# A change to a kernel

A Trainium2 kernel in Tile for eight cores. Each change is traced through the code before it is run; then its result is given, and at the end why.

## The inputs

From the reference program:

~~~python
kernel_name = 'mk_audio_tower_d1_tok_audfeat768_r4_e9f6dd'
~~~

The reference program's inputs, by name, type and shape, before any split over the cores:

~~~text
x: bfloat16 [8, 1024, 192]
L0_tok_w: bfloat16 [192, 1]
L0_tok_b: bfloat16 [1]
L0_attn_Wq: bfloat16 [4, 192, 192]
L0_attn_bq: bfloat16 [4, 192]
L0_attn_Wk: bfloat16 [4, 192, 192]
L0_attn_bk: bfloat16 [4, 192]
L0_attn_Wv: bfloat16 [4, 192, 192]
L0_attn_bv: bfloat16 [4, 192]
L0_attn_Wc: bfloat16 [4, 192, 192]
L0_attn_bc: bfloat16 [4, 192]
L0_attn_Wo: bfloat16 [4, 192, 192]
L0_attn_bo: bfloat16 [4, 192]
L0_attn_g1: bfloat16 [4, 192]
L0_attn_b1: bfloat16 [4, 192]
L0_attn_Wi: bfloat16 [4, 192, 768]
L0_attn_bi: bfloat16 [4, 768]
L0_attn_Wo2: bfloat16 [4, 768, 192]
L0_attn_bo2: bfloat16 [4, 192]
L0_attn_g2: bfloat16 [4, 192]
L0_attn_b2: bfloat16 [4, 192]
L0_ffn_enc_w: bfloat16 [192, 64]
L0_ffn_enc_b: bfloat16 [64]
L0_ffn_sw_w: bfloat16 [64, 8]
L0_ffn_sw_b: bfloat16 [8]
L0_ffn_w1: bfloat16 [8, 192, 64]
L0_ffn_b1: bfloat16 [8, 64]
L0_ffn_w2: bfloat16 [8, 64, 192]
L0_ffn_b2: bfloat16 [8, 192]
~~~

## The kernel

This version passes the check below. Lines that stand in the diff are not repeated here, as marked.

~~~python
import math
from concourse import bass, mybir
import concourse.tile as tile
F32 = mybir.dt.float32
BF = mybir.dt.bfloat16
HF = mybir.dt.float16
I32 = mybir.dt.int32
AF = mybir.ActivationFunctionType
ALU = mybir.AluOpType
AX = mybir.AxisListType
L, H, D, DH, F = 4, 12, 192, 16, 768
NTOK, S = 1024, 717
NB = 6
# ... lines 14 to 20 stand in the diff
class K:
    def __init__(self, tc, ins, outs):
        self.tc, self.nc, self.ins, self.outs = tc, tc.nc, ins, outs
    def mm(self, out, lhsT, rhs, start, stop):
        self.nc.tensor.matmul(out, lhsT=lhsT, rhs=rhs, start=start, stop=stop)
    def tr_(self, out, in_, ident):
        self.nc.tensor.transpose(out, in_, ident)
    def st(self, shape, dt, name):
        return self.cp.tile(shape, dt, name=name)
    def t_bank(self):
        return self.pp.tile([128, 512], F32, tag="t", bufs=2, name="t_ps")
    def s_bank(self):
        return self.pp.tile([128, 2, 512], F32, tag="s", bufs=2, name="s_ps")
# ... lines 34 to 67 stand in the diff
        self.w_b = self.sp.tile([128, D], BF, name="w_b")
        nc.scalar.dma_start(out=self.w_b[:], in_=ins["L0_tok_w"][:, 0].partition_broadcast(128))
# ... lines 70 to 82 stand in the diff
                                fill=-0.5, base=0, channel_multiplier=1)
        self.m8 = st([128, 8, 8], F32, "m8")
        nc.gpsimd.memset(self.m8[:], 1.0)
        nc.gpsimd.affine_select(out=self.m8[:], in_=self.m8[:], pattern=[[1, 8], [-1, 8]], compare_op=ALU.is_gt,
                                fill=0.0, base=0, channel_multiplier=0)
        self.iota = self.sp.tile([128, 768], HF, name="iota")
        nc.gpsimd.iota(self.iota[:], pattern=[[1, 768]], base=0, channel_multiplier=0, allow_small_or_imprecise_dtypes=True)
        self.mhalf = st([128, 3], F32, "mhalf")
        nc.gpsimd.memset(self.mhalf[:], -0.5)
# ... lines 92 to 98 stand in the diff
        z.memset(self.RX[:], 0.0)
        z.tensor_copy(self.RX[64:128, 128:192], self.idf[64:128, 64:128])
        pv = st([64, 128], BF, "pvrows")
        pw = st([32, 128], BF, "pwrows")
        nc.vector.memset(pv[:], 0.0)
        nc.vector.memset(pw[:], 0.0)
        dma(pv[0:24, :], ins["L0_attn_bi"][:, :].rearrange("l (k p) -> (l k) p", p=128))
        for i, nm in enumerate(("g1", "b1", "g2", "b2")):
            a = ins["L0_attn_" + nm]
            dma(pv[24 + 4 * i:28 + 4 * i, :], a[:, 0:128])
            dma(pw[4 * i:4 * i + 4, 64:128], a[:, 128:192])
        dma(pv[40:44, :], ins["L0_ffn_b1"][:, :].rearrange("(c e) r -> c (e r)", e=2))
        dma(pw[16:17, 0:64], ins["L0_ffn_enc_b"][:].unsqueeze(0))
        self.pvrows, self.pwrows = pv, pw
        self.encA = st([128, 64], BF, "encA")
        self.encB = st([128, 64], BF, "encB")
        z.memset(self.encB[0:64], 0.0)
        dma(self.encA[:], ins["L0_ffn_enc_w"][0:128, :])
        dma(self.encB[64:128], ins["L0_ffn_enc_w"][128:192, :])
        self.sw = st([65, 8], BF, "sw")
        dma(self.sw[0:64, :], ins["L0_ffn_sw_w"][:, :])
        dma(self.sw[64:65, :], ins["L0_ffn_sw_b"][:].unsqueeze(0))
        self.w1A = st([128, 8, 64], BF, "w1A")
        self.w1B = st([128, 8, 64], BF, "w1B")
        z.memset(self.w1B[0:64], 0.0)
        w1 = ins["L0_ffn_w1"]
        dma(self.w1A[:], w1[:, 0:128, :].rearrange("e d r -> d e r"))
        dma(self.w1B[64:128], w1[:, 128:192, :].rearrange("e d r -> d e r"))
        self.w2 = st([128, 4, D], BF, "w2")
        dma(self.w2[:], ins["L0_ffn_w2"][:, :, :].rearrange("(c e) r d -> (e r) c d", e=2))
        self.b2 = st([8, D], BF, "b2")
        dma(self.b2[:], ins["L0_ffn_b2"][:, :])
        z = nc.gpsimd
        self.xT = [(st([128, QS], HF, f"xTA{h}"), st([128, QS], HF, f"xTB{h}")) for h in range(2)]
        self.aT = [(st([128, QS], HF, "aTA"), st([128, QS], HF, "aTB"))] * 2
        self.cxT = [(st([128, QS], HF, "cxTA"), st([128, QS], HF, "cxTB"))] * 2
        self.hT = [st([128, 6, QS], HF, "hT")] * 2
        for A, B in (self.xT[0], self.xT[1], self.aT[0]):
            z.memset(A[:, 320:], 0.0)
            z.memset(B[:], 0.0)
            z.memset(B[0:1, :], 1.0)
        z.memset(self.cxT[0][0][:, 320:], 0.0)
        z.memset(self.cxT[0][1][:], 0.0)
# ... lines 142 to 151 stand in the diff
        for p in range(2):
            for h in range(2 - p):
                z.memset(self.V[p][h][:, :, :, 16:17], 2.0)
# ... lines 155 to 171 stand in the diff
    def e_tiles(self):
        st = lambda sh, dt, nm: self.ep.tile(sh, dt, name=nm)
        z = self.nc.gpsimd
        self.E2AA = [st([128, 3, 2, QS], BF, f"E2AA{i}") for i in range(HP)]
        self.E1AA = [st([128, 2, 768], HF, f"E1AA{i}") for i in range(HP)]
        self.ET = [st([128, 12, 128], HF, f"ET{i}") for i in range(2)]
        self.E1AB = [st([128, 3, 2, QS], HF, f"E1AB{i}") for i in range(HP)]
        self.G = [st([128, 3, 2, QS], BF, f"G{i}") for i in range(4)]
        self.E2BA = self.E2AB = [self.G[0], self.G[2]]
        self.E2BB = [self.G[1], self.G[3]]
        self.E1BB = [st([128, 2, 768], HF, f"E1BB{i}") for i in range(2)]
        for t in self.E1AB + self.G:
            z.memset(t[:, :, :, 332:], 1.0)
        for t in self.E1BB:
            z.memset(t[:], 1.0)
    def e1tba(self, i):
        return self.G[2 * i + 1][:].bitcast(HF).rearrange("p r h (l k) -> p (r h l) k", l=3)
    def consts2(self):
# ... lines 190 to 196 stand in the diff
                                fill=0.0, base=0, channel_multiplier=-64)
        nc.gpsimd.affine_select(out=self.sel[:], in_=self.sel[:], pattern=[[-1, 512]], compare_op=ALU.is_ge,
                                fill=0.0, base=63, channel_multiplier=64)
        tr = self.tr_bank(BF)
        self.tr_(tr[:, 0:64], self.pvrows[:, :], self.idb[0:64, 0:64])
        self.tr_(tr[:, 64:96], self.pwrows[:, :], self.idb[0:32, 0:32])
        self.pc = self.st([128, 64], F32, "pc")
        self.pd = self.st([128, 32], F32, "pd")
        nc.vector.tensor_copy(self.pc[:], tr[:, 0:64])
        nc.vector.tensor_copy(self.pd[:], tr[:, 64:96])
    def select(self):
        nc, wp = self.nc, self.sp
        prod = wp.tile([128, 8, D], F32, name="prod", bufs=1)
        s = wp.tile([128, 8], F32, name="s", bufs=1)
        for j0 in (0, 4):
            nc.vector.tensor_tensor(prod[:, j0:j0 + 4], self.x_sb[:, j0:j0 + 4],
                                    self.w_b[:].unsqueeze(1).broadcast_to([128, 4, D]), op=ALU.mult)
            nc.vector.tensor_reduce(s[:, j0:j0 + 4], prod[:, j0:j0 + 4], axis=AX.X, op=ALU.add)
        nc.vector.tensor_scalar(s[:], s[:], self.tokb[:], None, op0=ALU.add)
        ns = wp.tile([128, 8], F32, name="ns", bufs=1)
        nc.vector.tensor_scalar(ns[:], s[:], -1.0, None, op0=ALU.mult)
        sB = wp.tile([128, 8, 128], F32, name="sB", bufs=1)
        nc.vector.tensor_copy(sB[:], s[:].unsqueeze(2).broadcast_to([128, 8, 128]))
        srow = self.s_bank()
# ... lines 221 to 233 stand in the diff
                                s[:].unsqueeze(1).broadcast_to([128, 8, 8]), op=ALU.is_equal)
        nc.vector.tensor_tensor(eq[:], eq[:], self.m8[:], op=ALU.mult)
        cr = wp.tile([128, 8], F32, name="cr", bufs=1)
        nc.vector.tensor_reduce(cr[:], eq[:], axis=AX.X, op=ALU.add)
        nc.vector.tensor_tensor(TC[:], TC[:], cr[:], op=ALU.add)
        rank = wp.tile([128, 8], F32, name="rank", bufs=1)
        nc.vector.tensor_scalar(SS[:], SS[:], 0.5, 512.0, op0=ALU.mult, op1=ALU.add)
        nc.vector.tensor_tensor(rank[:], SS[:], TC[:], op=ALU.add)
        oh = wp.tile([128, 8, 768], BF, name="oh", bufs=1)
        for j in range(8):
            nc.vector.tensor_scalar(oh[:, j], self.iota[:], rank[:, j:j + 1], None, op0=ALU.is_equal)
        for half in range(2):
            ys = [self.t_bank(), self.t_bank()]
            for lb in range(3):
                y = ys[lb // 2][:, (lb % 2) * D:(lb % 2 + 1) * D]
                b = half * 3 + lb
                for j in range(8):
                    self.mm(y, oh[:, j, b * 128:(b + 1) * 128], self.x_sb[:, j], j == 0, j == 7)
            hn = self.h_nat[:, half * 3:half * 3 + 3]
            nc.vector.tensor_copy(hn[:, 0:2], ys[0][:, 0:2 * D].rearrange("p (a d) -> p a d", a=2))
            nc.vector.tensor_copy(hn[:, 2], ys[1][:, 0:D])
            yv = [hn[:, 0], hn[:, 1], hn[:, 2]]
            self.ln_T(yv, half, 1e-5, None, self.xT[half])
    def ln_T(self, ys, half, eps, gb, dst):
        nc, wp = self.nc, self.wp
        n = HW[half]
        st6 = wp.tile([128, 3, 6], F32, name="st6", bufs=2)
        mv = wp.tile([128, 3, 2], F32, name="mv", bufs=2)
        for lb in range(3):
            nc.vector.bn_stats(st6[:, lb], ys[lb])
        for lb in range(3):
            nc.vector.bn_aggr(mv[:, lb], st6[:, lb])
        rstd = wp.tile([128, 3], F32, name="rstd", bufs=2)
        nc.gpsimd.tensor_scalar(rstd[:], mv[:, :, 1], eps, None, op0=ALU.add)
        nc.gpsimd.tensor_tensor(rstd[:], rstd[:], self.mhalf[:], op=ALU.pow)
        z = wp.tile([128, 3, D], HF, name="z16", bufs=2)
        for lb in range(3):
            nc.vector.tensor_scalar(z[:, lb], ys[lb], mv[:, lb, 0:1], rstd[:, lb:lb + 1],
                                    op0=ALU.subtract, op1=ALU.mult)
        self.toT(z, half, gb, dst)
    def toT(self, z, half, gb, dst):
        nc = self.nc
        n = HW[half]
        tr = self.tr_bank(HF)
        for lb in range(3):
            nr = ROWS[half * 3 + lb]
            self.tr_(tr[:, lb * 128:lb * 128 + nr], z[0:nr, lb, 0:128], self.idh[0:nr, 0:nr])
            self.tr_(tr[:, 384 + lb * 128:384 + lb * 128 + nr], z[0:nr, lb, 64:192], self.idh[0:nr, 0:nr])
        if gb is None:
            nc.vector.tensor_copy(dst[0][:, 0:n], tr[:, 0:n])
            nc.vector.tensor_copy(dst[1][64:128, 0:n], tr[64:128, 384:384 + n])
        else:
            l, gi = gb
            a, b = 24 + 4 * gi + l, 28 + 4 * gi + l
            nc.vector.tensor_scalar(dst[0][:, 0:n], tr[:, 0:n], self.pc[:, a:a + 1], self.pc[:, b:b + 1],
                                    op0=ALU.mult, op1=ALU.add)
            a, b = 4 * gi + l, 4 * gi + 4 + l
# ... lines 291 to 373 stand in the diff
        p, n = l % 2, HW[qh]
        for rl in range(3):
            s = self.s_bank()
            for hh in range(2):
# ... lines 378 to 384 stand in the diff
        if kh != qh:
            for rl in range(3):
                s = self.s_bank()
                for hh in range(2):
                    g, a = self.hsl(hp, hh)
                    self.mm(s[:, hh, 0:n], self.cT[p][kh][:, g, rl * 128:rl * 128 + 128],
                            self.cM[:, g, a, 0:n], True, True)
                self.nc.scalar.activation(dst[:, rl, :, 0:n], s[:, :, 0:n], AF.Exp, scale=-1.0)
                yield
            return
        s = self.s_bank()
        for hh in range(2):
            g, a = self.hsl(hp, hh)
            self.mm(s[:, hh, 0:n], self.cT[p][kh][:, g, 0:128], self.cM[:, g, a, 0:n], True, True)
        self.nc.scalar.activation(dst[:, :, 0:n], s[:, :, 0:n], AF.Exp, scale=-1.0)
        yield
        s = self.s_bank()
        for hh in range(2):
            g, a = self.hsl(hp, hh)
            self.mm(s[:, hh, 0:256], self.cT[p][kh][:, g, 128:256], self.cM[:, g, a, 128:384], True, True)
            self.mm(s[:, hh, 256:n], self.cT[p][kh][:, g, 256:384], self.cM[:, g, a, 256:n], True, True)
        self.nc.scalar.activation(dst[:, :, QS:QS + n], s[:, :, 0:n], AF.Exp, scale=-1.0)
        yield
    def sym(self, src, dst, nblk):
        self.nc.sync.dma_start_transpose(out=dst, in_=src)
    def pv(self, l, hp, qh):
        nc, p = self.nc, l % 2
        acc = self.pp.tile([128, 512], F32, tag="pv", bufs=1, name="pv_ps")
        av = acc[:, 0:204].rearrange("p (h l m d) -> p h l m d", h=2, l=3, m=2)
        i2 = hp % 2
        for hh in range(2):
            h = 2 * hp + hh
            for lb in range(3):
                cs = slice(lb * 128, lb * 128 + 128)
                for m in range(2):
                    ops = []
                    for r in range(NB):
                        kh, rl = r // 3, r % 3
                        kr = ROWS[r]
                        if m == 1:
                            e = ((self.E2AA[hp], self.E2AB[i2]), (self.E2BA[i2], self.E2BB[i2]))[kh][qh][0:kr, rl, hh, cs]
                        elif kh == qh:
                            if rl <= lb:
                                src = (self.E1AA[hp], self.E1BB[i2])[qh]
                                o = (0, 384, 640)[rl] + (lb - rl) * 128
                                e = src[0:kr, hh, o:o + 128]
                            else:
                                src = self.ET[i2]
                                e = src[0:kr, hh * 6 + {(1, 0): 1, (2, 0): 2, (2, 1): 4}[(rl, lb)]]
                        elif kh == 0:
                            e = self.E1AB[hp][0:kr, rl, hh, cs]
# ... lines 436 to 446 stand in the diff
        nc.vector.tensor_tensor(cm[:].rearrange("p h l m d -> p (h l m) d"), af[:, :, 0:DH],
                                rec.unsqueeze(2).broadcast_to([128, 12, DH]), op=ALU.mult)
        o = self.ctx[qh][:, :, 2 * hp * DH:(2 * hp + 2) * DH].rearrange("p l (h d) -> p h l d", h=2)
        nc.vector.tensor_tensor(o, cm[:, :, :, 0], cm[:, :, :, 1], op=ALU.add)
    def tail(self, l, half):
        nc, wp = self.nc, self.wp
        n = HW[half]
        cA, cB = self.cxT[half]
        self.toT(self.ctx[half], half, None, (cA, cB))
        yield
        xA, xB = self.xT[half]
        aA, aB = self.aT[half]
        ts = [self.t_bank(), self.t_bank()]
# ... lines 460 to 487 stand in the diff
    def moe(self, half):
        nc, wp = self.nc, self.wp
        n = HW[half]
        xA, xB = self.xT[half]
        tA, tB = self.aT[half]
        ts = [self.t_bank(), self.t_bank()]
        ys = [ts[lb // 2][:, (lb % 2) * D:(lb % 2 + 1) * D] for lb in range(3)]
        for lb in range(3):
            cs = slice(lb * 128, lb * 128 + 128)
            self.mm(ys[lb], self.idb[:], self.h_nat[:, half * 3 + lb], True, False)
            self.mm(ys[lb][:, 0:128], xA[:, cs], self.idb[:], False, False)
            self.mm(ys[lb], xB[:, cs], self.RX[:], False, True)
        h2 = self.E2AA[half][:].rearrange("p a b c -> p (a b c)")[:, 0:6 * D].bitcast(F32).rearrange("p (a d) -> p a d", a=3)
        yield from self.pad(4)
        nc.scalar.activation(h2[:, 0:2].rearrange("p a d -> p (a d)"), ts[0][:, 0:2 * D], AF.Copy)
        nc.scalar.activation(h2[:, 2], ts[1][:, 0:D], AF.Copy)
        self.ln_T([h2[:, lb] for lb in range(3)], half, 1e-5, None, (tA, tB))
        yield from self.pad(4)
        t = self.t_bank()
        self.mm(t[0:64, 0:n], self.encA[:], tA[:, 0:n], True, False)
        self.mm(t[0:64, 0:n], self.encB[:], tB[:, 0:n], False, True)
        e1 = self.E1AA[2 + half][:].rearrange("p a b -> p (a b)")
        eT = e1[0:65, 0:QS]
        nc.gpsimd.memset(eT[64:65, :], 1.0)
        nc.gpsimd.memset(eT[0:64, 320:], 0.0)
        nc.vector.tensor_scalar(eT[0:64, 0:n], t[0:64, 0:n], self.pd[0:64, 16:17], None, op0=ALU.add)
        t = self.t_bank()
        for lb in range(3):
            self.mm(t[:, lb * 8:lb * 8 + 8], eT[:, lb * 128:lb * 128 + 128], self.sw[:], True, True)
        lg = wp.tile([128, 3, 8], F32, name="lg", bufs=2)
        nc.vector.tensor_copy(lg[:].rearrange("p a e -> p (a e)"), t[:, 0:24])
        mx = wp.tile([128, 3], F32, name="mx", bufs=2)
        nc.vector.tensor_reduce(mx[:], lg[:], axis=AX.X, op=ALU.max)
        df = wp.tile([128, 3, 8], F32, name="df", bufs=2)
        mxb = mx[:].unsqueeze(2).broadcast_to([128, 3, 8])
        nc.vector.tensor_tensor(df[:], lg[:], mxb, op=ALU.subtract)
        ex = wp.tile([128, 3, 8], F32, name="ex", bufs=2)
        yield from self.pad(6)
        nc.scalar.activation(ex[:].rearrange("p a e -> p (a e)"), df[:].rearrange("p a e -> p (a e)"), AF.Exp)
        sm = wp.tile([128, 3], F32, name="sm", bufs=2)
        nc.vector.tensor_reduce(sm[:], ex[:], axis=AX.X, op=ALU.add)
        nc.vector.reciprocal(sm[:], sm[:])
        ix = wp.tile([128, 3, 8], F32, name="ix", bufs=2)
        nc.vector.tensor_scalar(ix[:], df[:], 0.0, 100.0, op0=ALU.is_lt, op1=ALU.mult)
        nc.vector.tensor_tensor(ix[:], ix[:], self.iota8[:], op=ALU.add)
        mi = wp.tile([128, 3], F32, name="mi", bufs=2)
        nc.vector.tensor_reduce(mi[:], ix[:], axis=AX.X, op=ALU.min)
        nc.vector.tensor_tensor(ix[:], ix[:], mi[:].unsqueeze(2).broadcast_to([128, 3, 8]), op=ALU.is_equal)
        gt = wp.tile([128, 3, 8], HF, name="gt", bufs=2)
        nc.vector.tensor_tensor(gt[:], ix[:], sm[:].unsqueeze(2).broadcast_to([128, 3, 8]), op=ALU.mult)
        tr = self.tr_bank(HF)
        for lb in range(3):
            self.tr_(tr[0:8, lb * 128:lb * 128 + 128], gt[:, lb], self.idh[:])
        gT = e1[0:8, QS:2 * QS]
        nc.vector.tensor_copy(gT, tr[0:8, 0:QS])
        yield from self.pad(6)
        hg = self.E1AA[half][:].rearrange("p a (b c) -> p (a b) c", b=2)
        nc.gpsimd.memset(hg[:, :, 320:], 0.0)
        for c in range(4):
            t = self.t_bank()
            self.mm(t[:, 0:n], self.w1A[:, 2 * c:2 * c + 2].rearrange("p e r -> p (e r)"), tA[:, 0:n], True, False)
            self.mm(t[:, 0:n], self.w1B[:, 2 * c:2 * c + 2].rearrange("p e r -> p (e r)"), tB[:, 0:n], False, True)
            h1 = e1[:, (2 + c % 2) * QS:(3 + c % 2) * QS]
            nc.scalar.activation(h1[:, 0:n], t[:, 0:n], AF.Gelu, bias=self.pc[:, 40 + c:41 + c])
            t = self.t_bank()
            self.mm(t[:, 0:n], self.sel[:, c * 128:c * 128 + 128], gT[:, 0:n], True, True)
            nc.vector.tensor_tensor(hg[:, c, 0:n], h1[:, 0:n], t[:, 0:n], op=ALU.mult)
        ts = [self.t_bank(), self.t_bank()]
        ys = [ts[lb // 2][:, (lb % 2) * D:(lb % 2 + 1) * D] for lb in range(3)]
        for lb in range(3):
            cs = slice(lb * 128, lb * 128 + 128)
            self.mm(ys[lb], gT[:, cs], self.b2[:], True, False)
            for c in range(4):
                self.mm(ys[lb], hg[:, c, cs], self.w2[:, c], False, c == 3)
        yield
        on = self.out_nat[:, half * 3:half * 3 + 3]
        nc.vector.tensor_tensor(on[:, 0:2].rearrange("p a d -> p (a d)"), ts[0][:, 0:2 * D],
                                h2[:, 0:2].rearrange("p a d -> p (a d)"), op=ALU.add)
# ... lines 566 to 579 stand in the diff
                        for _ in self.qkvc(0, half):
                            pass
                    for l in range(L):
                        self.layer(l)
                    self.bg_flush()
            self.gather()
    def pad(self, n):
        for _ in range(n):
            yield
    def fill(self, gen):
        for _ in gen:
            self.bg_step()
    def bg_step(self):
        self.tick += 1
        while self.bg:
            try:
                w = next(self.bg[0])
            except StopIteration:
                self.bg.pop(0)
                continue
            break
    def bg_flush(self):
        while self.bg:
            for _ in self.bg.pop(0):
                pass
    def post(self, l, half):
        yield from self.tail(l, half)
        if l < L - 1:
            yield from self.qkvc(l + 1, half)
# ... lines 609 to 616 stand in the diff
        self.bg_flush()
        if l < L - 1:
# ... lines 619 to 645 stand in the diff
        tc, nc = self.tc, self.nc
        gp = self.tc.sbuf_pool(name="gath", bufs=1)
        every = gp.__enter__().tile([128, 8, NB * D], BF, name="every")
        mine = self.out_nat
        with tc.collective(replica_groups=[list(range(8))], shared_outs=[every[:]], sems=1) as cc:
            (recv,) = cc.sems
            cc.remote_dma_broadcast_einops(every[:], mine[:].rearrange("p b d -> p (b d)"), remote_sem=recv,
                                           repeat="R p f -> S p R f")
            cc.wait_inc(recv, 16, acquire=[every[:]])
        out = self.outs[0]
        ev = every[:].rearrange("p r (b d) -> p r b d", b=NB)
        for r in range(8):
            eng = (nc.sync, nc.scalar, nc.gpsimd)[r % 3]
            eng.dma_start(out=out[r, 0:640, :].rearrange("(b p) d -> p b d", p=128), in_=ev[:, r, 0:5])
            eng.dma_start(out=out[r, 640:S, :], in_=ev[0:77, r, 5])
        gp.__exit__(None, None, None)
def kernel(tc, ins, outs):
    K(tc, ins, outs).run()
~~~

## The check

Each version is built for the chip and then run in the instruction-level simulator with its race detector on. The run must end, and the outputs must be finite and agree with the reference within bounds. A version can fail by a data race, a semaphore race, a deadlock, NaN or inf, wrong values, a read of memory that it has not written, or a refusal by the build. The simulator fills memory that was never written with NaN and refuses most reads of bytes that still belong to an earlier tile. Tile gives a tile its slot at its first write; tiles of one tag take their slots in the order in which the code first writes them, while other ready work may be reordered; a deadlock over slots is found when the kernel is built. The race detector takes semaphore waits and drains, with what follows from them, as order. Queue order serves between TensorE's matmuls and transposes, except in the row-tile case below; on another engine it does not order a compute instruction's write after an earlier compute instruction's read, whatever the distance. It also counts as data races, when nothing orders them, two engines on one PSUM bank and 32-partition quadrant, reads included; two matmuls from different row tiles of one tiling mode into one bank and quadrant; and two Pool instructions in which different Q7 cores both read or both write the same 16 partitions, the cores being counted from each operand's start partition. A wait on an engine's compute instruction covers its earlier compute instructions. Most reads of SBUF or PSUM bytes last written under another tensor's name are refused, padding included.

## Change 1, to the kernel above

~~~diff
--- before.py
+++ after.py
@@ -14,7 +14,7 @@
 HW = (384, 333)
 QS = 384
 ROWS = (128, 128, 128, 128, 128, 77)
-BETA_STANDIN = 0.6
+SHIFT = 16.0
 HP = 6
 def input_shard_spec():
     return {"x": (("core_a", "core_b", "hbm"), None, None)}
@@ -34,34 +34,49 @@
     def tr_bank(self, dt):
         return self.pp.tile([128, 1024], dt, tag="tr", bufs=1, name="tr_ps")
     def dma(self, out, in_):
-        self.ndma = getattr(self, "ndma", 0) + 1
-        (self.nc.sync, self.nc.gpsimd)[self.ndma % 2].dma_start(out=out, in_=in_)
+        if self.early:
+            self.ndma += 1
+            (self.nc.sync, self.nc.scalar)[self.ndma % 2].dma_start(out=out, in_=in_)
+        else:
+            self.nc.sync.dma_start(out=out, in_=in_)
+    def weight_tiles(self):
+        w = {}
+        for nm, shape in (("WA", [128, 2, D]), ("WB", [128, 2, D]), ("SA", [128, 2, D]), ("SB", [128, 2, D]),
+                          ("PA", [128, 2, 3, 128]), ("PB", [128, 2, 3, 128]), ("WoA", [128, D]), ("WoB", [128, D]), ("RBo", [128, D]),
+                          ("RBo2", [128, D]), ("WiA", [128, F]), ("WiB", [128, F]), ("W2", [128, 6, D])):
+            w[nm] = self.st(shape, BF, "w" + nm)
+        z = self.nc.vector
+        for nm in ("WB", "SB", "WoB", "RBo", "RBo2", "WiB"):
+            z.memset(w[nm][0:64], 0.0)
+        for nm in ("PA", "PB"):
+            z.memset(w[nm][:], 0.0)
+        for nm in ("RBo", "RBo2"):
+            z.memset(w[nm][64:128, 0:128], 0.0)
+            self.nc.gpsimd.tensor_copy(w[nm][64:128, 128:192], self.idf[64:128, 64:128])
+        self.w = w
     def load_layer(self, l):
-        ins, dma = self.ins, self.dma
-        w = {}
-        for nm, shape in (("WA", [128, 4, D]), ("WB", [128, 4, D]), ("WoA", [128, D]), ("WoB", [128, D]), ("RBo", [128, D]),
-                          ("RBo2", [128, D]), ("WiA", [128, F]), ("WiB", [128, F]), ("W2", [128, 6, D])):
-            w[nm] = self.lp.tile(shape, BF, name="w" + nm, bufs=1)
-        for nm in ("WB", "WoB", "RBo", "RBo2", "WiB"):
-            self.nc.gpsimd.memset(w[nm][0:64], 0.0)
-        for m, nm in enumerate(("c", "k", "q", "v")):
-            a = ins["L0_attn_W" + nm]
-            dma(w["WA"][:, m], a[l, 0:128, :])
-            dma(w["WB"][64:128, m], a[l, 128:192, :])
-            dma(w["WB"][0:1, m], ins["L0_attn_b" + nm][l:l + 1, :])
+        ins, dma, w = self.ins, self.dma, self.w
+        for tA, tB, names in (("SA", "SB", "qk"), ("WA", "WB", "cv")):
+            for m, nm in enumerate(names):
+                a = ins["L0_attn_W" + nm]
+                dma(w[tA][:, m], a[l, 0:128, :])
+                dma(w[tB][64:128, m], a[l, 128:192, :])
+                dma(w[tB][0:1, m], ins["L0_attn_b" + nm][l:l + 1, :])
         dma(w["WoA"][:], ins["L0_attn_Wo"][l, 0:128, :])
         dma(w["WoB"][64:128], ins["L0_attn_Wo"][l, 128:192, :])
-        for r, nm in ((w["RBo"], "bo"), (w["RBo2"], "bo2")):
-            self.nc.gpsimd.memset(r[64:128, 0:128], 0.0)
-            self.nc.gpsimd.tensor_copy(r[64:128, 128:192], self.idf[64:128, 64:128])
-            dma(r[0:1], ins["L0_attn_" + nm][l:l + 1, :])
+        dma(w["RBo"][0:1], ins["L0_attn_bo"][l:l + 1, :])
         dma(w["WiA"][:], ins["L0_attn_Wi"][l, 0:128, :])
         dma(w["WiB"][64:128], ins["L0_attn_Wi"][l, 128:192, :])
+        dma(w["RBo2"][0:1], ins["L0_attn_bo2"][l:l + 1, :])
         dma(w["W2"][:], ins["L0_attn_Wo2"][l].rearrange("(k p) n -> p k n", p=128))
-        self.lw[l] = w
+        for src, dst in ((w["SA"], w["PA"]), (w["SB"], w["PB"])):
+            for m in range(2):
+                self.nc.gpsimd.tensor_copy(dst[:, m].rearrange("p g (a d) -> p (g a) d", a=4)[:, :, 0:DH],
+                                           src[:, m].rearrange("p (h d) -> p h d", d=DH))
     def load(self):
         nc, ins = self.nc, self.ins
         st = self.st
+        self.early, self.ndma = True, 0
         self.x_sb = self.sp.tile([128, 8, D], BF, name="x_sb")
         xv = ins["x"][0].rearrange("(p j) d -> p j d", j=8)
         nc.sync.dma_start(out=self.x_sb[:, 0:4], in_=xv[:, 0:4])
@@ -70,13 +85,16 @@
         nc.scalar.dma_start(out=self.x_sb[:, 4:8], in_=xv[:, 4:8])
         self.tokb = st([128, 1], BF, "tokb")
         nc.gpsimd.dma_start(out=self.tokb[:], in_=ins["L0_tok_b"][:].partition_broadcast(128))
+        self.qM = st([128, 3, 4, QS], HF, "qM")
+        self.cM = st([128, 3, 4, QS], BF, "cM")
+        nc.vector.memset(self.qM[:], 0.0)
+        nc.vector.memset(self.cM[:], 0.0)
         self.idf = st([128, 128], F32, "idf")
         nc.gpsimd.memset(self.idf[:], 0.0)
         nc.gpsimd.affine_select(out=self.idf[:], in_=self.idf[:], pattern=[[-1, 128]], compare_op=ALU.not_equal,
                                 fill=1.0, base=0, channel_multiplier=1)
         self.idh = st([128, 128], HF, "idh")
         self.idb = st([128, 128], BF, "idb")
-        self.dI = st([128, 128], HF, "dI")
         self.m2 = self.sp.tile([128, 8, 128], BF, name="m2")
         nc.gpsimd.memset(self.m2[:], 0.5)
         nc.gpsimd.affine_select(out=self.m2[:], in_=self.m2[:], pattern=[[0, 8], [-1, 128]], compare_op=ALU.is_gt,
@@ -92,7 +110,7 @@
         self.iota8 = st([128, 3, 8], F32, "iota8")
         nc.gpsimd.iota(self.iota8[:], pattern=[[0, 3], [1, 8]], base=0, channel_multiplier=0, allow_small_or_imprecise_dtypes=True)
         dma = self.dma
-        self.lw = {}
+        self.weight_tiles()
         self.load_layer(0)
         z = nc.gpsimd
         self.RX = st([128, D], BF, "RX")
@@ -142,10 +160,6 @@
         k1, c1, v1 = st([128, 3, QS], HF, "kTB"), st([128, 3, QS], BF, "cTB"), st([128, 3, H, 17], HF, "VB")
         self.kT = [[st([128, 3, QS], HF, f"kTA{p}"), k1] for p in range(2)]
         self.qT = [st([128, 3, QS], HF, f"qT{h}") for h in range(2)]
-        self.qM = st([128, 3, 4, QS], HF, "qM")
-        self.cM = st([128, 3, 4, QS], BF, "cM")
-        z.memset(self.qM[:], 0.0)
-        z.memset(self.cM[:], 0.0)
         z.memset(self.qT[1][:, :, 320:], 0.0)
         self.cT = [[st([128, 3, QS], BF, f"cTA{p}"), c1] for p in range(2)]
         self.V = [[st([128, 3, H, 17], HF, f"VA{p}"), v1] for p in range(2)]
@@ -155,17 +169,10 @@
                 if h:
                     z.memset(self.kT[p][h][:, :, 320:], 0.0)
                     z.memset(self.cT[p][h][:, :, 320:], 0.0)
-        self.qn = [st([128, 3, H, 32], HF, "qn")] * 2
-        self.kn = [st([128, 3, H, 32], HF, "kn")] * 2
-        self.cn = [st([128, 3, H, 32], BF, "cn")] * 2
-        for h in range(1):
-            z.memset(self.qn[h][:, :, :, 16:], 0.0)
-            z.memset(self.kn[h][:, :, :, 16:], 0.0)
-            z.memset(self.kn[h][:, :, :, 16:17], 1.0)
-            z.memset(self.cn[h][:, :, :, 16:], 0.0)
-        self.onesb = st([128, 128], BF, "onesb")
-        z.memset(self.onesb[:], 1.0)
-        self.Kms = [st([128, H], F32, f"Kms{p}") for p in range(2)]
+        self.cn = st([128, 3, H, 32], BF, "cn")
+        z.memset(self.cn[:, :, :, 16:], 0.0)
+        self.shift = st([128, 1], F32, "shift")
+        z.memset(self.shift[:], -SHIFT)
         self.recs = st([128, L, 2, HP, 12], F32, "recs")
         self.h_nat = st([128, NB, D], BF, "h_nat")
         self.out_nat = st([128, NB, D], BF, "out_nat")
@@ -190,7 +197,6 @@
         nc = self.nc
         nc.vector.tensor_copy(self.idh[:], self.idf[:])
         nc.vector.tensor_copy(self.idb[:], self.idf[:])
-        nc.vector.tensor_scalar(self.dI[:], self.idf[:], 1.0 - math.exp(-1.0), None, op0=ALU.mult)
         self.sel = self.st([8, 512], BF, "sel")
         nc.gpsimd.memset(self.sel[:], 1.0)
         nc.gpsimd.affine_select(out=self.sel[:], in_=self.sel[:], pattern=[[1, 512]], compare_op=ALU.is_ge,
@@ -221,13 +227,15 @@
         sr = srow[:].rearrange("p a b -> p (a b)")
         for j in range(8):
             self.tr_(sr[:, j * 128:(j + 1) * 128], sB[:, j], self.idf[:])
+        sS = wp.tile([128, 1024], F32, name="sS", bufs=1)
+        nc.vector.tensor_copy(sS[:], sr)
         SS = wp.tile([128, 8], F32, name="SS", bufs=1)
         TC = wp.tile([128, 8], F32, name="TC", bufs=1)
         for j in range(8):
             jk = wp.tile([128, 1024], BF, name="jk", bufs=2)
             nc.scalar.activation(jk[:], sr, AF.Sign, bias=ns[:, j:j + 1], accum_out=SS[:, j:j + 1])
             jk2 = wp.tile([128, 1024], BF, name="jk2", bufs=2)
-            nc.vector.scalar_tensor_tensor(jk2[:], sr, s[:, j:j + 1], self.m2[:].rearrange("p a b -> p (a b)"),
+            nc.vector.scalar_tensor_tensor(jk2[:], sS[:], s[:, j:j + 1], self.m2[:].rearrange("p a b -> p (a b)"),
                                            op0=ALU.is_equal, op1=ALU.mult, accum_out=TC[:, j:j + 1])
         eq = wp.tile([128, 8, 8], F32, name="eq", bufs=1)
         nc.vector.tensor_tensor(eq[:], s[:].unsqueeze(2).broadcast_to([128, 8, 8]),
@@ -291,83 +299,65 @@
             nc.vector.tensor_scalar(dst[1][64:128, 0:n], tr[64:128, 384:384 + n], self.pd[64:128, a:a + 1], self.pd[64:128, b:b + 1],
                                     op0=ALU.mult, op1=ALU.add)
     def qkvc(self, l, half):
-        nc, wp = self.nc, self.wp
+        nc, wp, w = self.nc, self.wp, self.w
         p = l % 2
         n = HW[half]
         xA, xB = self.xT[half]
-        qn, kn, cn, V = self.qn[half], self.kn[half], self.cn[half], self.V[p][half]
+        cn, V = self.cn, self.V[p][half]
         craw = wp.tile([128, 3, D], BF, name="craw", bufs=1)
+        sqc = wp.tile([128, 3, D], BF, name="sqc", bufs=1)
+        nrm = wp.tile([128, 3, H], F32, name="nrm", bufs=2)
         hd = lambda a: a.rearrange("p (h d) -> p h d", d=DH)
         for lb in range(3):
             cs = slice(lb * 128, lb * 128 + 128)
             t1 = self.t_bank()
-            self.mm(t1[:, 0:384], xA[:, cs], self.lw[l]["WA"][:, 0:2].rearrange("p m n -> p (m n)"), True, False)
-            self.mm(t1[:, 0:384], xB[:, cs], self.lw[l]["WB"][:, 0:2].rearrange("p m n -> p (m n)"), False, True)
+            self.mm(t1[:, 0:384], xA[:, cs], w["WA"][:].rearrange("p m n -> p (m n)"), True, False)
+            self.mm(t1[:, 0:384], xB[:, cs], w["WB"][:].rearrange("p m n -> p (m n)"), False, True)
             nc.vector.tensor_copy(craw[:, lb], t1[:, 0:D])
-            nc.vector.tensor_copy(kn[:, lb, :, 0:DH], hd(t1[:, D:2 * D]))
-            t2 = self.t_bank()
-            self.mm(t2[:, 0:384], xA[:, cs], self.lw[l]["WA"][:, 2:4].rearrange("p m n -> p (m n)"), True, False)
-            self.mm(t2[:, 0:384], xB[:, cs], self.lw[l]["WB"][:, 2:4].rearrange("p m n -> p (m n)"), False, True)
-            nc.vector.tensor_scalar(qn[:, lb, :, 0:DH], hd(t2[:, 0:D]), 0.25, None, op0=ALU.mult)
-            nc.vector.tensor_copy(V[:, lb, :, 0:DH], hd(t2[:, D:2 * D]))
+            nc.vector.tensor_copy(V[:, lb, :, 0:DH], hd(t1[:, D:2 * D]))
+            nc.vector.tensor_tensor(sqc[:, lb], craw[:, lb], craw[:, lb], op=ALU.mult)
+            nc.vector.tensor_reduce(nrm[:, lb], hd(sqc[:, lb]), axis=AX.X, op=ALU.add)
             yield
-        sqc = wp.tile([128, 3, D], BF, name="sqc", bufs=1)
-        sqq = wp.tile([128, 3, H, DH], BF, name="sqq", bufs=1)
-        nrm = wp.tile([128, 2, 3, H], F32, name="nrm", bufs=2)
-        if half == 0:
-            sqk = wp.tile([128, 3, H, DH], BF, name="sqk", bufs=1)
-            nc.gpsimd.tensor_tensor(sqk[:], kn[:, :, :, 0:DH], kn[:, :, :, 0:DH], op=ALU.mult)
-            t = self.t_bank()
-            for lb in range(3):
-                self.mm(t[:, 0:D], self.onesb[:], sqk[:, lb].rearrange("p h d -> p (h d)"), lb == 0, lb == 2)
-            nc.vector.tensor_reduce(self.Kms[p][:], hd(t[:, 0:D]), axis=AX.X, op=ALU.add)
-        nc.gpsimd.tensor_tensor(sqc[:], craw[:], craw[:], op=ALU.mult)
-        nc.vector.tensor_reduce(nrm[:, 0], sqc[:].rearrange("p b (h d) -> p b h d", d=DH), axis=AX.X, op=ALU.add)
-        nc.gpsimd.tensor_tensor(sqq[:], qn[:, :, :, 0:DH], qn[:, :, :, 0:DH], op=ALU.mult)
-        nc.vector.tensor_reduce(nrm[:, 1], sqq[:], axis=AX.X, op=ALU.add)
-        nc.vector.tensor_tensor(nrm[:, 1], nrm[:, 1], self.Kms[p][:].unsqueeze(1).broadcast_to([128, 3, H]), op=ALU.mult)
-        nf = nrm[:].rearrange("p a b h -> p (a b h)")
-        y = wp.tile([128, 72], F32, name="nwt", bufs=2)
-        xh = wp.tile([128, 72], F32, name="xh", bufs=2)
-        tt = wp.tile([128, 72], F32, name="tt", bufs=2)
+        nf = nrm[:].rearrange("p b h -> p (b h)")
+        y = wp.tile([128, 36], F32, name="nwt", bufs=2)
+        tt = wp.tile([128, 36], F32, name="tt", bufs=2)
         nc.vector.tensor_scalar(y[:].bitcast(I32), nf.bitcast(I32), -0.5, 1597463007.0, op0=ALU.mult, op1=ALU.add)
-        nc.vector.tensor_scalar(xh[:], nf, -0.5, None, op0=ALU.mult)
         for _ in range(2):
-            nc.vector.tensor_tensor(tt[:], y[:], y[:], op=ALU.mult)
-            nc.vector.tensor_tensor(tt[:], tt[:], xh[:], op=ALU.mult)
+            nc.vector.scalar_tensor_tensor(tt[:], nf, -0.5, y[:], op0=ALU.mult, op1=ALU.mult)
+            nc.vector.tensor_tensor(tt[:], tt[:], y[:], op=ALU.mult)
             nc.vector.scalar_tensor_tensor(y[:], tt[:], 1.5, y[:], op0=ALU.add, op1=ALU.mult)
         nc.vector.tensor_tensor(cn[:, :, :, 0:DH], craw[:].rearrange("p b (h d) -> p b h d", d=DH),
-                                y[:, 0:36].rearrange("p (b h) -> p b h", h=H).unsqueeze(3).broadcast_to([128, 3, H, DH]),
+                                y[:].rearrange("p (b h) -> p b h", h=H).unsqueeze(3).broadcast_to([128, 3, H, DH]),
                                 op=ALU.mult)
-        nc.vector.scalar_tensor_tensor(qn[:, :, :, DH], nrm[:, 1], -BETA_STANDIN / math.sqrt(HW[0]),
-                                       y[:, 36:72].rearrange("p (b h) -> p b h", h=H), op0=ALU.mult, op1=ALU.mult)
-        yield
-        for g in range(3):
-            tr = self.tr_bank(HF)
-            for ti, src in ((0, qn), (1, kn)):
-                for lb in range(3):
-                    nr = ROWS[half * 3 + lb]
-                    self.tr_(tr[:, ti * QS + lb * 128:ti * QS + lb * 128 + nr],
-                             src[0:nr, lb, 4 * g:4 * g + 4].rearrange("p h d -> p (h d)"), self.idh[0:nr, 0:nr])
-            nc.vector.tensor_copy(self.qT[half][:, g, 0:n], tr[:, 0:n])
-            nc.vector.tensor_copy(self.kT[p][half][:, g, 0:n], tr[:, QS:QS + n])
+        yield
+        for m, dst in ((1, self.kT[p][half]), (0, self.qT[half])):
+            for g in range(3):
+                t = self.t_bank()
+                self.mm(t[:, 0:n], w["PA"][:, m, g], xA[:, 0:n], True, False)
+                self.mm(t[:, 0:n], w["PB"][:, m, g], xB[:, 0:n], False, True)
+                nc.vector.tensor_copy(dst[:, g, 0:n], t[:, 0:n])
+            if m:
+                self.transpose_c(l, half)
             yield
+    def transpose_c(self, l, half):
+        nc, n = self.nc, HW[half]
         for gs in ((0, 1), (2,)):
             tr = self.tr_bank(BF)
             for gi, g in enumerate(gs):
                 for lb in range(3):
                     nr = ROWS[half * 3 + lb]
                     self.tr_(tr[:, gi * QS + lb * 128:gi * QS + lb * 128 + nr],
-                             cn[0:nr, lb, 4 * g:4 * g + 4].rearrange("p h d -> p (h d)"), self.idb[0:nr, 0:nr])
+                             self.cn[0:nr, lb, 4 * g:4 * g + 4].rearrange("p h d -> p (h d)"), self.idb[0:nr, 0:nr])
             ng = len(gs)
-            nc.vector.tensor_copy(self.cT[p][half][:, gs[0]:gs[0] + ng, 0:n],
+            nc.vector.tensor_copy(self.cT[l % 2][half][:, gs[0]:gs[0] + ng, 0:n],
                                   tr[:, 0:ng * QS].rearrange("p (t q) -> p t q", t=ng)[:, :, 0:n])
     def masks(self, which, l, half):
         src = self.qT[half] if which == "q" else self.cT[l % 2][half]
         dst = self.qM if which == "q" else self.cM
-        for a in range(4):
-            ps = slice(32 * a, 32 * a + 32)
-            self.nc.sync.dma_start(out=dst[ps, :, a], in_=src[ps])
+        for g in range(3):
+            for a in range(4):
+                ps = slice(32 * a, 32 * a + 32)
+                self.nc.sync.dma_start(out=dst[ps, g, a], in_=src[ps, g])
     def hsl(self, hp, hh):
         return hp // 2, 2 * (hp % 2) + hh
     def sc2(self, l, hp, kh, qh, dst):
@@ -378,7 +368,7 @@
                 g, a = self.hsl(hp, hh)
                 self.mm(s[:, hh, 0:n], self.kT[p][kh][:, g, rl * 128:rl * 128 + 128],
                         self.qM[:, g, a, 0:n], True, True)
-            self.nc.scalar.activation(dst[:, rl, :, 0:n], s[:, :, 0:n], AF.Exp)
+            self.nc.scalar.activation(dst[:, rl, :, 0:n], s[:, :, 0:n], AF.Exp, bias=self.shift[:], scale=0.25)
             yield
     def sc1(self, l, hp, kh, qh, dst):
         p, n = l % 2, HW[qh]
@@ -436,11 +426,12 @@
                         else:
                             e = self.e1tba(i2)[0:kr, (lb * 2 + hh) * 3 + rl]
                         ops.append((e, self.V[p][kh][0:kr, rl, h]))
-                    if m == 0:
-                        ops.append((self.dI[:], self.V[p][qh][:, lb, h]))
                     for i, (a, b) in enumerate(ops):
                         self.mm(av[:, hh, lb, m], a, b, i == 0, i == len(ops) - 1)
         af = acc[:, 0:204].rearrange("p (c d) -> p c d", d=17)
+        a0 = av[:, :, :, 0]
+        nc.vector.scalar_tensor_tensor(a0, self.V[p][qh][:, :, 2 * hp:2 * hp + 2].rearrange("p l h d -> p h l d"),
+                                       1.0 - math.exp(-1.0), a0, op0=ALU.mult, op1=ALU.add)
         rec = self.recs[:, l, qh, hp]
         nc.vector.reciprocal(rec, af[:, :, 16])
         cm = self.wp.tile([128, 2, 3, 2, DH], F32, name="cm", bufs=2)
@@ -460,28 +451,28 @@
         ys = [ts[lb // 2][:, (lb % 2) * D:(lb % 2 + 1) * D] for lb in range(3)]
         for lb in range(3):
             cs = slice(lb * 128, lb * 128 + 128)
-            self.mm(ys[lb], xB[:, cs], self.lw[l]["RBo"][:], True, False)
+            self.mm(ys[lb], xB[:, cs], self.w["RBo"][:], True, False)
             self.mm(ys[lb][:, 0:128], xA[:, cs], self.idb[:], False, False)
-            self.mm(ys[lb], cA[:, cs], self.lw[l]["WoA"][:], False, False)
-            self.mm(ys[lb], cB[:, cs], self.lw[l]["WoB"][:], False, True)
+            self.mm(ys[lb], cA[:, cs], self.w["WoA"][:], False, False)
+            self.mm(ys[lb], cB[:, cs], self.w["WoB"][:], False, True)
         yield
         self.ln_T(ys, half, 1e-12, (l, 0), (aA, aB))
         yield from self.pad(8)
         hT = self.hT[half]
         for k in range(6):
             t = self.t_bank()
-            self.mm(t[:, 0:n], self.lw[l]["WiA"][:, k * 128:k * 128 + 128], aA[:, 0:n], True, False)
-            self.mm(t[:, 0:n], self.lw[l]["WiB"][:, k * 128:k * 128 + 128], aB[:, 0:n], False, True)
+            self.mm(t[:, 0:n], self.w["WiA"][:, k * 128:k * 128 + 128], aA[:, 0:n], True, False)
+            self.mm(t[:, 0:n], self.w["WiB"][:, k * 128:k * 128 + 128], aB[:, 0:n], False, True)
             nc.scalar.activation(hT[:, k, 0:n], t[:, 0:n], AF.Gelu, bias=self.pc[:, l * 6 + k:l * 6 + k + 1])
         yield
         ts = [self.t_bank(), self.t_bank()]
         ys = [ts[lb // 2][:, (lb % 2) * D:(lb % 2 + 1) * D] for lb in range(3)]
         for lb in range(3):
             cs = slice(lb * 128, lb * 128 + 128)
-            self.mm(ys[lb], aB[:, cs], self.lw[l]["RBo2"][:], True, False)
+            self.mm(ys[lb], aB[:, cs], self.w["RBo2"][:], True, False)
             self.mm(ys[lb][:, 0:128], aA[:, cs], self.idb[:], False, False)
             for k in range(6):
-                self.mm(ys[lb], hT[:, k, cs], self.lw[l]["W2"][:, k], False, k == 5)
+                self.mm(ys[lb], hT[:, k, cs], self.w["W2"][:, k], False, k == 5)
         yield
         self.ln_T(ys, half, 1e-12, (l, 2), (xA, xB))
         yield
@@ -566,14 +557,14 @@
         nc.vector.tensor_tensor(on[:, 2], ts[1][:, 0:D], h2[:, 2], op=ALU.add)
     def run(self):
         tc = self.tc
-        with tc.sbuf_pool(name="const", bufs=1) as self.cp, tc.sbuf_pool(name="lw", bufs=2) as self.lp, \
-                tc.sbuf_pool(name="work", bufs=2) as self.wp, tc.psum_pool(name="psum", bufs=1) as self.pp:
+        with tc.sbuf_pool(name="const", bufs=1) as self.cp, tc.sbuf_pool(name="work", bufs=2) as self.wp, tc.psum_pool(name="psum", bufs=1) as self.pp:
             with tc.sbuf_pool(name="sel", bufs=1) as self.sp:
                 self.load()
                 self.consts2()
                 self.select()
             with tc.sbuf_pool(name="E", bufs=1) as self.ep:
                 self.e_tiles()
+                self.early = False
                 self.bg, self.tick, self.ctx = [], 0, [None, None]
                 with tc.manual_schedule(engines={mybir.EngineType.Activation}):
                     for half in range(2):
@@ -609,8 +600,8 @@
         else:
             yield from self.moe(half)
     def layer(self, l):
+        self.masks("c", l, 0)
         self.masks("q", l, 0)
-        self.masks("c", l, 0)
         for hp in range(HP):
             self.fill(self.sc1(l, hp, 0, 0, self.E1AA[hp]))
             self.fill(self.sc2(l, hp, 0, 0, self.E2AA[hp]))
@@ -619,27 +610,35 @@
             self.load_layer(l + 1)
         self.masks("c", l, 1)
         self.ctx[0] = self.wp.tile([128, 3, D], HF, name="ctx0", bufs=1)
-        for hp in range(HP):
+        def ab(hp):
             i2 = hp % 2
             self.fill(self.sc1(l, hp, 0, 1, self.E1AB[hp]))
             self.sym(self.E1AA[hp][:].rearrange("p h c -> p (h c)"), self.ET[i2][:], 12)
             self.sym(self.E1AB[hp][:].rearrange("p r h c -> p (r h c)"), self.e1tba(i2), 18)
-            self.fill(self.sc2(l, hp, 1, 0, self.E2BA[i2]))
-            if hp:
-                self.pv(l, hp - 1, 0)
-        self.pv(l, HP - 1, 0)
+        self.fill(self.sc2(l, 0, 1, 0, self.E2BA[0]))
+        self.fill(self.sc2(l, 1, 1, 0, self.E2BA[1]))
+        ab(0)
+        for hp in range(HP):
+            if hp < HP - 1:
+                ab(hp + 1)
+            self.pv(l, hp, 0)
+            if hp < HP - 2:
+                self.fill(self.sc2(l, hp + 2, 1, 0, self.E2BA[hp % 2]))
         self.masks("q", l, 1)
         self.ctx[1] = self.wp.tile([128, 3, D], HF, name="ctx1", bufs=1)
         self.bg.append(self.post(l, 0))
-        for hp in range(HP):
+        def bb(hp):
             i2 = hp % 2
             self.fill(self.sc1(l, hp, 1, 1, self.E1BB[i2]))
             self.sym(self.E1BB[i2][:].rearrange("p h c -> p (h c)"), self.ET[i2][:], 12)
-            self.fill(self.sc2(l, hp, 0, 1, self.E2AB[i2]))
-            self.fill(self.sc2(l, hp, 1, 1, self.E2BB[i2]))
-            if hp:
-                self.pv(l, hp - 1, 1)
-        self.pv(l, HP - 1, 1)
+        bb(0)
+        bb(1)
+        for hp in range(HP):
+            self.fill(self.sc2(l, hp, 0, 1, self.E2AB[hp % 2]))
+            self.fill(self.sc2(l, hp, 1, 1, self.E2BB[hp % 2]))
+            self.pv(l, hp, 1)
+            if hp < HP - 2:
+                bb(hp + 2)
         self.bg_flush()
         self.bg.append(self.post(l, 1))
     def gather(self):
~~~

### Trace

1. Hunks in order.
 - Constants: `BETA_STANDIN` goes, `SHIFT = 16.0` comes.
 - `dma`: sync/scalar alternation while `early`, sync only afterwards.
 - `weight_tiles` is new: 13 tiles from `self.st`, made once. `load_layer` fills them through `self.w`; it used to make new `self.lp` tiles per layer and store them in `self.lw[l]`.
 - `load`: `qM`/`cM` move earlier; `dI`, `qn`, `kn`, `onesb` and `Kms` go; `shift` comes.
 - `select`: SBUF copy `sS` of the PSUM row.
 - `qkvc`: q and k come straight from padded weights `PA`/`PB`; `transpose_c` is split out; `masks` goes per `g`.
 - `sc2`: bias and scale in the activation. `pv`: diagonal term moved from TensorE to VectorE.
 - `tail`: `self.lw[l][...]` becomes `self.w[...]`.
 - `run`: the `lw` pool goes. `layer`: hp loops re-pipelined with `ab` and `bb`.

2. Padded projections. `SA[:, m]` is written on all 128 rows. `SB[0:64]` is memset, row 0 takes the bias and rows 64:128 come by DMA. `PA` and `PB` are memset whole, and the copy fills d 0:16 of each 32-wide head slot: `"p g (a d) -> p (g a) d", a=4` gives 12 heads of 32, against 12 heads of 16 in the source. Names "qk" give m=0 for q and m=1 for k, matching `((1, kT), (0, qT))`. Each product `t[:, 0:n]` is at most 384 fp32 columns, inside one bank. Rows 16:32 of each slot come out zero, so they add nothing to the scores. No unwritten byte is read here.

3. Score scale. Before, 0.25 was folded into q, with a shift in column 16. Now `AF.Exp, bias=self.shift[:], scale=0.25` gives exp(0.25·qk − 16). Does the constant change the result? It cancels between the V columns and the 2.0 column of the same m=1 group. The E2 tiles are BF, which has fp32's exponent range, so the 16 alone does not underflow. `shift` is memset in `load`. This closes for ordinary score sizes.

4. `pv` diagonal. `a0` is `[p, h, l, 17]` in PSUM fp32, and the V view is rearranged to the same order. The VectorE operation has one PSUM tensor input and one SBUF input, which the Trainium skill's PSUM page allows, and it writes a 4-byte dtype. The diagonal of E1 is exp(−1), and adding (1 − exp(−1))·V restores weight 1; column 16 is included, so the denominator follows. Tile orders it after the matmuls and before the reciprocal.

5. `select`. `sS` is written whole by `nc.vector.tensor_copy(sS[:], sr)` before `scalar_tensor_tensor` reads it. ScalarE still reads `sr` from PSUM, and Tile serializes two engines on a bank. `sS` adds 4 KiB to a pool whose region is given up before `E`, whose six `E2AA` tiles alone take 27 KiB. In `const`, the old weight tiles had `bufs=1`, so moving them adds only `PA`/`PB` (3072 bytes), while `qn` and `kn` return 4608. Space closes.

6. Norm chain. `nrm` is now 36 values and `nf`, `y` and `tt` match. `scalar_tensor_tensor(tt, nf, -0.5, y)` times `y` gives −0.5·n·y², then +1.5, times `y`: the same Newton step. `cn` columns 16: are memset. `transpose_c` reads `cn` after its write and before the next half's `qkvc`.

7. E tiles in `layer`. G0/G2 hold `E2BA`, G1/G3 hold `e1tba`. Order: sc2 into G0, then G2, `ab(0)` into ET0 and G1; at hp=0, `ab(1)` into ET1 and G3, `pv(0)` reads ET0, G0, G1, then sc2(2) refills G0. At hp=1, `ab(2)` refills ET0 and G1 after `pv(0)`. At hp=5 neither `ab` nor sc2 runs. In the second phase `bb(2)` refills E1BB0 and ET0 only after `pv(0)`, and `bb(5)` follows `pv(3)`. Every pair keeps parity, so this closes.

8. Weights over layers. `layer(l)` calls `self.bg_flush()`, then `self.load_layer(l + 1)` under `if l < L - 1:`, and only later `self.bg.append(self.post(l, 0))`. Whose weights does `tail(l, 0)` then see?
 - Before: `load_layer(1)` made new tiles of the same tags and stored them in `self.lw[1]`, while `tail(0, 0)` named `self.lw[0]["WoA"]`. With `bufs=1` the new tile could take its slot only after the old one's last reader, and the scheduler could issue those readers first. Tile identity kept the layers apart.
 - Now: `dma(w["WoA"][:], ins["L0_attn_Wo"][l, 0:128, :])` with l=1 writes the one `self.w["WoA"]`. The read `self.mm(ys[lb], cA[:, cs], self.w["WoA"][:], False, False)` of `tail(0, 0)` is traced later, so Tile's access history makes it a read after that write.

9. First trip by hand, l=0. `load` fills `self.w` with layer 0. The two `qkvc(0, half)` calls read layer 0, correctly. After the first score loop, `load_layer(1)` overwrites `RBo`, `WoA`, `WoB`, `WiA`, `WiB`, `RBo2` and `W2`. `tail(0, 0)`, stepped as background in the second phase, uses layer 1's output projection, FFN weights and the `bo` and `bo2` biases, with layer 0's `pc` scales. `qkvc(1, 0)` correctly needs layer 1. `post(0, 1)` is appended at the end and drains in `layer(1)` before `load_layer(2)`, so `tail(0, 1)` also reads layer 1.

10. Middle and last trips. At l=1 both tails use layer 2, and at l=2 both use layer 3. At l=3 no load occurs and the tails use layer 3, correctly. Three of four layers' post-attention blocks therefore use the next layer's weights. Could a deferred load save this? `load_layer` is a plain method, not a generator put in `bg`, and the lines between `bg_flush` and its call are printed, with nothing between. Layer 0's `Wo`, `Wi` and `Wo2` are overwritten before any instruction reads them.

11. Other failure kinds from the same fault. The DMAs and `PA`/`PB` copies are on tracked tiles, so Tile orders them and no race follows. No slot is awaited, since the tiles are permanent. The values stay finite because LN follows each block. Remaining DMAs: `masks` writes 32-partition slices per `g` and `a`, covering the same bytes as before.

12. Weighing. Steps 2 to 7 found no refusal, race or unwritten read. Step 9's fault is certain on every schedule, because it lies in the traced order of write and read. It would be harmless only if the per-layer weights were equal, and they are indexed `[l]` from separately stored layers. The forecast is finite output that disagrees with the reference.

Verdict before the run: it gives wrong values (chance of passing: 4 in 100).

### Result

The version was refused by the build.

~~~text
AssertionError: scalar_tensor_tensor: in0 lowers to [[612, 128], [17, 2], [204, 3], [1, 17]], which has 3 free dimensions of more than one element; the compiler back end takes at most two besides the partition dimension (contiguous dimensions merge: slice or rearrange the operand so that they do, or issue one scalar_tensor_tensor per outer index) (the compiler back end: "ScalarTensorTensor instruction requires 2D or 3D inputs")
~~~

## Trying a fix

In the message, `in0` is the `V` operand of the `scalar_tensor_tensor` that the change adds in `pv`: 612 = 3·12·17 is its row, 17 steps the head, 204 = 12·17 the block, and 17 elements are read. In `p h l d` order the head step 17 and block step 204 cannot merge, so three free dimensions remain and two are allowed. `a0` merges, because its head step 102 equals 3·34. One instruction per head leaves `V` with [204, 3] and [1, 17]. The other printed uses fit. Behind the refusal stands the fault of steps 9 and 10: `load_layer(l + 1)` overwrites weights that both tails of layer l need. Permanent tiles can stay if the tail weights load separately, layer l's after `bg_flush` in `layer(l)`, once the previous layer's last tail is traced.

~~~diff
--- before.py
+++ after.py
@@ -63,4 +63,10 @@
                 dma(w[tB][64:128, m], a[l, 128:192, :])
                 dma(w[tB][0:1, m], ins["L0_attn_b" + nm][l:l + 1, :])
+        for src, dst in ((w["SA"], w["PA"]), (w["SB"], w["PB"])):
+            for m in range(2):
+                self.nc.gpsimd.tensor_copy(dst[:, m].rearrange("p g (a d) -> p (g a) d", a=4)[:, :, 0:DH],
+                                           src[:, m].rearrange("p (h d) -> p h d", d=DH))
+    def load_tail(self, l):
+        ins, dma, w = self.ins, self.dma, self.w
         dma(w["WoA"][:], ins["L0_attn_Wo"][l, 0:128, :])
         dma(w["WoB"][64:128], ins["L0_attn_Wo"][l, 128:192, :])
@@ -70,8 +76,4 @@
         dma(w["RBo2"][0:1], ins["L0_attn_bo2"][l:l + 1, :])
         dma(w["W2"][:], ins["L0_attn_Wo2"][l].rearrange("(k p) n -> p k n", p=128))
-        for src, dst in ((w["SA"], w["PA"]), (w["SB"], w["PB"])):
-            for m in range(2):
-                self.nc.gpsimd.tensor_copy(dst[:, m].rearrange("p g (a d) -> p (g a) d", a=4)[:, :, 0:DH],
-                                           src[:, m].rearrange("p (h d) -> p h d", d=DH))
     def load(self):
         nc, ins = self.nc, self.ins
@@ -113,4 +115,5 @@
         self.weight_tiles()
         self.load_layer(0)
+        self.load_tail(0)
         z = nc.gpsimd
         self.RX = st([128, D], BF, "RX")
@@ -430,7 +433,8 @@
                         self.mm(av[:, hh, lb, m], a, b, i == 0, i == len(ops) - 1)
         af = acc[:, 0:204].rearrange("p (c d) -> p c d", d=17)
-        a0 = av[:, :, :, 0]
-        nc.vector.scalar_tensor_tensor(a0, self.V[p][qh][:, :, 2 * hp:2 * hp + 2].rearrange("p l h d -> p h l d"),
-                                       1.0 - math.exp(-1.0), a0, op0=ALU.mult, op1=ALU.add)
+        for hh in range(2):
+            a0 = av[:, hh, :, 0]
+            nc.vector.scalar_tensor_tensor(a0, self.V[p][qh][:, :, 2 * hp + hh],
+                                           1.0 - math.exp(-1.0), a0, op0=ALU.mult, op1=ALU.add)
         rec = self.recs[:, l, qh, hp]
         nc.vector.reciprocal(rec, af[:, :, 16])
@@ -607,4 +611,6 @@
             self.fill(self.sc2(l, hp, 0, 0, self.E2AA[hp]))
         self.bg_flush()
+        if l:
+            self.load_tail(l)
         if l < L - 1:
             self.load_layer(l + 1)
~~~

Each head's operands now have two free dimensions, and the two instructions together cover the same 2·3·17 elements. Both tails of layer l read layer l's output and FFN weights, while `qkvc(l + 1, half)` still finds its projections loaded. No tile is added, so space is unchanged. The new overwrites follow the traced reads of the previous layer, and Tile orders them. The remaining risk is a further fault in the rescheduled loops or the constant shift, which the refusal hid. Chance of passing: 82 in 100.

The patched version passed the check.

The run confirms that the build accepts one instruction per head and that the outputs agree with the reference; it was not on a chip. The patch cures the refusal. The split load mends step 9's fault by the code, but no run tested that hunk alone. Given up are one wider VectorE operation in `pv` and the loading of tail weights one layer ahead; tail tiles made per layer, as before, would be another place to mend.

## Why change 1 failed

The deciding rule comes from the message: after contiguous dimensions merge, each input of a `scalar_tensor_tensor` may keep at most two free dimensions besides the partition. Before the change the diagonal was a matmul with `self.dI`, so the instruction did not exist.

The second fault's rule is that a read of a permanent tile gets the last write traced before it. Separate tiles per layer had kept the layers' weights apart.

On a chip. The build refuses this version, so no program exists and nothing reaches a chip.

The trace in hindsight. Step 4 went wrong. It said "the V view is rearranged to the same order" and checked memory, dtype and the count of PSUM inputs, but assumed that an equal logical shape made the operand legal. The printed `V` shape was enough to work out its steps. Step 12 took from steps 2 to 7 that no refusal was to be expected, though none of them counted the free dimensions of that operand. Its forecast of finite output falls with that: the build refused the version before any value was computed.

Steps 8 to 10 named a second fault, which by the code is real, but the build stopped first, so its wrong values were never run. The patched version mends both at once and agrees with the reference, which is consistent with those steps and does not test them alone.

To carry over. When a change adds a `scalar_tensor_tensor` or alters the view that one reads, write out the steps and counts of each tensor input, merge the contiguous dimensions, and count the free dimensions left. Matching logical shapes do not settle it.
